# A change to a kernel

A Trainium2 kernel in raw Bass. Each change is traced through the code before it is run; then its result is given, and at the end why.

## The inputs

From the reference program:

~~~python
kernel_name = 'mk_cond_resid_d4_seqx_r2_0bb943'
~~~

The reference program's inputs, by name, type and shape:

~~~text
x: float32 [8, 512, 512]
fside_BxSxS_0: float32 [8, 512, 512]
itok_B_18_1004: int32 [8]
itok_B_0_5: int32 [8]
itok_B_0_8: int32 [8]
itok_B_0_3: int32 [8]
L0_cond_Wq: float32 [512, 512]
L0_cond_bq: float32 [512]
L0_cond_Wk: float32 [512, 512]
L0_cond_bk: float32 [512]
L0_cond_Wv: float32 [512, 512]
L0_cond_bv: float32 [512]
L0_cond_Wo: float32 [512, 512]
L0_cond_bo: float32 [512]
L0_cond_b_prev: float32 [1, 1, 512]
L0_cond_b_self: float32 [1, 1, 512]
L1_cond_braak_embed: float32 [6, 512]
L2_cond_W1: float32 [10, 512, 128]
L2_cond_b1: float32 [10, 128]
L2_cond_W2: float32 [10, 128, 512]
L2_cond_b2: float32 [10, 512]
L2_cond_gamma: float32 [10, 512]
L2_cond_beta: float32 [10, 512]
L3_cond_lora_A: float32 [4, 16, 512]
L3_cond_lora_B: float32 [4, 512, 16]
L3_cond_lang_embed: float32 [4, 512]
~~~

## The kernel

This version passes the check below. Parts that the changes do not touch are left out, as marked.

~~~python
from contextlib import ExitStack
import numpy as np
import concourse.bass as bass
from concourse import mybir
F32 = mybir.dt.float32
F16 = mybir.dt.float16
I32 = mybir.dt.int32
ALU = mybir.AluOpType
ACT = mybir.ActivationFunctionType
AX_X = mybir.AxisListType.X
B, S, D = 8, 512, 512
H, DH = 16, 32
P = 128
NT = S // P
ND = D // P
NG, NJ = H // 4, 4
NSTEP = NG * NT
STAGES, LANGS, A, RLANGS, RANK = 6, 10, 128, 4, 16
SCALE = 1.0 / float(DH) ** 0.5
EPS = 1e-5
WS = 64.0
BIG = 32768.0
def as_pair(value):
    half = np.array([value, value], np.float16)
    return float(half.view(np.float32)[0])
BIG_PAIR, ONE_PAIR = as_pair(BIG), as_pair(1.0)
RS = 1024.0
PS = 1024.0
MASK_ROW = 3 * DH
SHIFT_ROW = MASK_ROW + 1
DMAS_PER_STACK = 3 * NJ * 16
LOW_ROW = 32
LR = 32
NROWS = LOW_ROW + H
def order_mid(tail, head):
# ... lines 36 to 46 left out
    def parts(step):
        return [("PART", n, step) for n in range(PARTS - 1)] + [step]
# ... lines 49 to 59 left out
    for n in range(NT):
        later[f16_at + 2 * n] = [("F16", n)]
    rows = sums = False
    for i, step in enumerate(slots):
        out.append(step)
        out += later.get(i, [])
        if maxima and i >= opens[maxima[0][1]]:
            out.append(maxima.pop(0))
        elif not maxima and not rows:
            out.append(("MROW",))
            rows = True
            late = i + PARTS
        if adapters:
            out += [a for a in (adapters.pop(0),) if a]
        if rows and not sums and i >= late and not adapters:
            out.append(("SROW",))
            sums = True
        if step[0] in ("K", "Q"):
# ... lines 78 to 80 left out
        if step == ("VS", 2):
            later.setdefault(i + PARTS - 1, []).append(("NEG",))
    assert rows and i >= max(later)
    return out + [a for a in adapters if a] + ([] if sums else [("SROW",)])
OPEN = (16, 13, 13, 13)
F16_AFTER = 6
PARTS = 3
WEIGHTS_AT = (("K", 0), ("Q", 1), ("K", 2))
NORMS_AT = (5, 7, 8, 9)
NEWTON = 15
NORM_PIECES = 6
# ... lines 92 to 95 left out
NIN_BANKS = (3, 0, 3, 1)
def plan_banks():
    uses = {k: [] for k in (0, 1, 2, 3, 4, 6)}
    def give(bank, step):
        uses[bank].append(step)
    n = m = 0
    for step in order_mid(False, True):
        if step[0] == "IN":
            give((1, 3)[step[1] % 2], step)
        elif step[0] in ("Q", "K", "KS", "VS", "V"):
# ... lines 106 to 110 left out
        elif step[0] in ("MROW", "SROW"):
# ... lines 112 to 126 left out
    for step in ORDER_L1:
        if step[0] in ring:
            give(ring[step[0]][step[1] % len(ring[step[0]])], step)
    for step in order_mid(True, False):
        if step[0] not in ("NORM", "SCALE", "SQ"):
# ... lines 132 to 134 left out
WHERE, USES = plan_banks()
ADAPTER_BANKS = (2, 3, 0, 1)
def order_last():
    norm = {t: [("NORM", t, n) for n in range(NORM_PIECES)] for t in (0, 2)}
    cut = ORDER_L1.index(("PV1", 1)) + 1
    return ([step for step in ORDER_L1[:cut]]
            + [("X2T", 0), ("P1T", 3), ("HID", 0), ("X2T", 1), ("PV1", 2), ("ADP", 0), ("HID", 1), ("SQ", 0),
               ("PV1", 3), ("ADP", 1), ("SQ", 1), ("X2T", 2)] + norm[0]
            + [("HID", 2), ("X2T", 3), ("SCALE", 0), ("HID", 3), ("X3T", 0), ("SCALE", 1), ("ADP", 2), ("LOW", 0),
               ("X3T", 1), ("SQ", 2), ("ADP", 3), ("LOW", 1), ("SQ", 3)] + norm[2]
            + [("LORA", 0), ("LORA", 1), ("SCALE", 2), ("X3T", 2), ("SCALE", 3), ("LOW", 2), ("X3T", 3),
               ("LORA", 2), ("LOW", 3), ("LORA", 3)])
def plan_last():
    order = [step for step in order_last() if step in WHERE and step[0] != "WO"]
    skip = [step for step in WHERE if step in order or step[0] == "NIN"]
    count = {k: (B - 1) * USES[k] + BEFORE[k] + min([WHERE[step][1] for step in skip if WHERE[step][0] == k]
                                                  + [USES[k]]) for k in USES}
    where = {}
    for step in order:
        k = ADAPTER_BANKS[step[1]] if step in ADAPTER_STEPS else WHERE[step][0]
        where[step] = (k, count[k])
        count[k] += 1
    return where
ADAPTER_STEPS = set(order_mid(True, False))
BEFORE = {k: NIN_BANKS.count(k) + (k == 2) for k in USES}
LAST = plan_last()
def build_program(nc, x, f, len_, stage_, lang_, rlang_, Wq, bq, Wk, bk, Wv, bv, Wo, bo, b_prev, b_self,
                  embed, W1, b1, W2, b2, gamma, beta, lora_A, lora_B, lang_embed, out):
    ctx = ExitStack()
    with ctx:
        def sb(name, shape, dt=F32):
            return ctx.enter_context(nc.sbuf_tensor(name, shape, dt))
        def sem(name):
            return ctx.enter_context(nc.semaphore(name))
# ... lines 169 to 180 left out
        head_rows = sb("head_rows", [NROWS, NG, P], F16)
        tiles_in = sb("tiles_in", [P, NT, D])
        xT = sb("xT", [P, 2, ND, S], F16)
        fT = sb("fT", [P, 2, ND, S], F16)
        f16 = sb("f16", [P, 2, NT, D], F16)
        qk32 = sb("qk32", [P, 3, S])
        half = sb("half", [P, 2, 4, S], F16)
        prod = sb("prod", [P, S])
        KQ = sb("KQ", [P, NJ, NG, 2, S], F16)
        V = sb("V", [P, NT, D])
# ... lines 191 to 203 left out
        p1_both = sb("p1_both", [P, 2, 2, S])
# ... lines 205 to 207 left out
        hT = sb("hT", [P, 2, P])
        y = sb("y", [P, 2, D])
        st = sb("st", [P, 2, 8])
        lowT = sb("lowT", [P, 2, P])
        w1 = sb("w1", [P, ND, A])
        w2 = sb("w2", [P, D])
        b1c = sb("b1c", [P, 1])
        b2r = sb("b2r", [P, D])
        gr = sb("gr", [P, D])
        br = sb("br", [P, D])
        small = sb("small", [LR, D])
        smallb = sb("smallb", [P, ND, RANK])
        smallb4 = sb("smallb4", [P, ND, ND, LR])
        erow = sb("erow", [NT, P])
        lowB = sb("lowB", [P, D])
        idx = sb("idx", [1, 4 * B], I32)
        lens_i = sb("lens_i", [B, 1], I32)
        lens_f = sb("lens_f", [B, 1])
        aT = xT
        p1 = p1_both[:, 0]
        p1T = p1_both[:, 1].bitcast(F16).rearrange("p a (h k n) -> p a h k n", h=2, k=NT)
        spread = p1_both[:].rearrange("p a b n -> p (a b) n")
        norms = q1[0:H]
        head_rows32 = t2[0:NROWS, :].rearrange("p (g n) -> p g n", g=NG)
        W_ORDER = (1, 0, 2, 3)
        x2T, xb, x3T, junk = big[:, 0, 0:2], big[:, 0, 2:4], big[:, 1, 0:2], big[:, 1, 2:4]
        stage32 = [big[:, n].rearrange("p a n -> p (a n)").rearrange("p (a n) -> p a n", a=ND) for n in range(2)]
        stage32 += [x1, V]
        kpos = t1[0:B, :]
        mask16 = vsT[0:B, 0, 0:S // 2].bitcast(F16)
        mask_dram = nc.dram_tensor("mask_rows", (B, S), F16, kind="Internal").ap()
        lone = {k: ctx.enter_context(nc.psum_tensor(f"bank{k}", [P, 512], F32)) for k in range(4)}
        pair = {k: ctx.enter_context(nc.psum_tensor(f"banks{k}", [P, 2, 512], F32)) for k in (4, 6)}
        full = {k: sem(f"full{k}") for k in USES}
        free = {k: sem(f"free{k}") for k in USES}
        def place(step, b):
            if isinstance(b, int) and b == B - 1 and step in LAST:
                return LAST[step]
            k, c = WHERE[step]
            return k, b * USES[k] + (BEFORE[k] + c)
        def bank(step, b=0):
            k = place(step, b)[0]
            return lone[k] if k < 4 else pair[k]
        def tile_of(step, b):
            view = bank(step, b)
            return view[:, 0, :] if len(view.shape) == 3 else view[:, :]
        def wait_free(eng, step, b):
            k, c = place(step, b)
            eng.wait_ge(free[k], c)
        def wait_full(eng, step, b):
            k, c = place(step, b)
            eng.wait_ge(full[k], c + 1)
        def wait_read(eng, step, b):
            k, c = place(step, b)
            eng.wait_ge(free[k], c + 1)
        def done(step, b=0):
            return full[place(step, b)[0]]
        def read(step, b=0):
            return free[place(step, b)[0]]
        vec_in = sem("vec_in")
        bo_in = sem("bo_in")
        idx_in = sem("idx_in")
        len_in = sem("len_in")
        w_in = [sem(f"w_in{n}") for n in range(4)]
        W_HALVES = 2
        vec_hi = sem("vec_hi")
        vec_lo = sem("vec_lo")
        consts = sem("consts")
        sel_ready = sem("sel_ready")
        rows_ready = sem("rows_ready")
        stack_rows = sem("stack_rows")
        w_hi_done = sem("w_hi_done")
        w_lo_done = sem("w_lo_done")
        sums_done = sem("sums_done")
        bias_full = sem("bias_full")
        bias_done = sem("bias_done")
        len_cast = sem("len_cast")
        mask_made = sem("mask_made")
        mask_out = sem("mask_out")
        tile_in = [sem(f"tile_in{n}") for n in range(NT)]
        in_hi = sem("in_hi")
        f_hi = sem("f_hi")
        f_lo = sem("f_lo")
        qk_hi = sem("qk_hi")
        qk_lo = sem("qk_lo")
        stacked = [sem(f"stacked{g}") for g in range(NG)]
        mask_in = sem("mask_in")
        shift_in = sem("shift_in")
        max_done = sem("max_done")
        MAXIMA = H * NT
        self_neg = sem("self_neg")
        self_diff = sem("self_diff")
        self_exp = sem("self_exp")
        den = sem("den")
        norms_done = sem("norms_done")
        norms_hi = sem("norms_hi")
        norms_lo = sem("norms_lo")
        pv_done = sem("pv_done")
        att_f32 = sem("att_f32")
        att_hi = sem("att_hi")
        att_lo = sem("att_lo")
        x_in = sem("x_in")
        prep_in = sem("prep_in")
# ... lines 311 to 329 left out
        def wait_used(eng, n, i):
            g, k = divmod(n, NT)
            if k == NT - 1:
                wait_full(eng, ("PV", g), i)
            else:
                eng.wait_ge(pv_done, i * NG * (NT - 1) + g * (NT - 1) + k + 1)
        in_loop = nc.Block()
        block = ctx.enter_context(in_loop)
        def hi_lo(eng, out_ap, left, right, first=True, last=True, part=None):
            pairs = [(l[lh], r[rh]) for l, r in zip(left, right) for lh, rh in ((0, 0), (1, 0), (0, 1))]
            each = len(pairs) // PARTS
            at = range(len(pairs)) if part is None else range(part * each, (part + 1) * each)
            for n in at:
                mm = eng.matmul(out_ap, pairs[n][0], pairs[n][1], start=(first and n == 0),
                                stop=(last and n == len(pairs) - 1))
            return mm
        @block.gpsimd
        def _(eng):
# ... lines 348 to 358 left out
                    eng.wait_ge(sel_ready, 1 + NG * n + g)
                    eng.affine_select(out=v, in_=v, compare_op=ALU.not_equal, fill=1.0 / RS, base=-g - low,
                                      pattern=[[-NG, NJ], [0, DH]], channel_multiplier=1).then_inc(sel_ready, 1)
            eng.wait_ge(sel_ready, 1 + 2 * NG)
            eng.iota(kpos, pattern=[[1, S]], base=0, channel_multiplier=0,
                     allow_small_or_imprecise_dtypes=True).then_inc(sel_ready, 1)
            eng.wait_ge(sel_ready, 2 + 2 * NG)
            eng.memset(KQ[MASK_ROW:P, :, :, 1, :].bitcast(F32), BIG_PAIR).then_inc(stack_rows, 1)
            eng.memset(KQ[MASK_ROW:P, :, :, 0, :].bitcast(F32), ONE_PAIR).then_inc(stack_rows, 1)
            eng.wait_ge(stack_rows, 2)
            def split(high, low, src, high_done, count, low_done):
                eng.tensor_tensor(high, src, ones[:, 0:1].to_broadcast([P, S]), ALU.mult).then_inc(high_done, 1)
                eng.wait_ge(high_done, count)
                eng.tensor_tensor(low, src, high, ALU.subtract).then_inc(low_done, 1)
            def mid(tail, head, i, order=None):
                b = i + 1 if tail else i
                for step in order or order_mid(tail, head):
                    if step[0] == "F16":
                        n = step[1]
                        wait_full(eng, ("IN", NT + n), b)
                        if tail:
                            wait_full(eng, ("PV1", NT - 1), i)
                        split(f16[:, 0, n, :], f16[:, 1, n, :], tiles_in[:, n, :], f_hi, b * NT + n + 1, f_lo)
                    elif step[0] == "HALF":
                        g, k = step[2], int(step[1] == "K")
                        wait_read(eng, step[1:], b)
                        if g >= 2:
                            eng.wait_ge(stacked[g - 2], b * DMAS_PER_STACK + DMAS_PER_STACK)
                        elif tail:
                            eng.wait_ge(stacked[NG - 2 + g], i * DMAS_PER_STACK + DMAS_PER_STACK)
                        hi = 0 if k else 2
                        split(half[:, g % 2, hi, :], half[:, g % 2, hi + 1, :], qk32[:, 2 if k else g % 2, :],
                              qk_hi, b * 2 * NG + 2 * g + 2 - k, qk_lo)
                    elif step[0] == "X2T":
                        t = step[1]
                        if t >= 2:
                            wait_read(eng, ("ADP", t - 2), i)
                        else:
                            wait_used(eng, NSTEP - 1, i)
                        if t == 0:
                            eng.wait_ge(par_in, i * 96 + 96)
                        wait_read(eng, ("PV1", t), i)
                        eng.tensor_tensor(xb[:, t % 2, :], x1[:, t, :], b2r[:, :], ALU.add).then_inc(xb_done, 1)
                    elif step[0] == "NORM" and step[2] == 0:
                        for t in (step[1], step[1] + 1):
                            wait_full(eng, ("X2T", t), i)
                            eng.wait_ge(xb_done, i * NT + t + 1)
                            eng.tensor_tensor(x1[:, t, :], x1[:, t, :], br[:, :], ALU.add).then_inc(xg_done, 1)
                    elif step[0] == "SCALE":
                        t = step[1]
                        eng.wait_ge(normed, i * NT + t + 1)
                        eng.tensor_tensor(y[:, t % 2, :], y[:, t % 2, :], gr[:, :], ALU.mult).then_inc(scaled, 1)
                        eng.wait_ge(scaled, i * NT + t + 1)
                        eng.wait_ge(xg_done, i * NT + t + 1)
                        eng.tensor_tensor(x1[:, t, :], y[:, t % 2, :], x1[:, t, :], ALU.add).then_inc(x3_done, 1)
            def add_bo(i):
                eng.wait_ge(x_in, i * 16 + 16)
                for t in range(NT):
                    eng.tensor_tensor(x1[:, t, :], x1[:, t, :], bo_rows[:, :], ALU.add).then_inc(x_bo, 1)
            eng.wait_ge(bo_in, 16)
            mid(False, True, 0)
            for i in range(B - 1):
                add_bo(i)
                mid(True, True, i)
            add_bo(B - 1)
            mid(True, False, B - 1, [step for step in order_last() if step in ADAPTER_STEPS])
        @block.sync
        def _(eng):
            def load_weight(n):
                w = (Wk, Wq, Wv, Wo)[n]
                eng.dma_start(stage32[n][:, :, :], w.rearrange("(t p) n -> p t n", p=P)).then_inc(w_in[n], 16)
            def load_tile(n, b):
                src = x if n < NT else f
                t = n % NT
                if isinstance(b, int):
                    rows = src[b, t * P:(t + 1) * P, :]
                else:
                    rows = src[bass.ds(b, 1), t * P:(t + 1) * P, :].rearrange("a p n -> (a p) n")
                eng.dma_start(tiles_in[:, t, :], rows).then_inc(tile_in[t], 16)
            def whole(src, b):
                if isinstance(b, int):
                    return src[b].rearrange("(t p) n -> p t n", p=P)
                return src[bass.ds(b, 1), :, :].rearrange("a (t p) n -> p (a t) n", p=P)
            def mid(tail, head, i, order=None):
                b = i + 1 if tail else i
                for step in order or order_mid(tail, head):
                    if step[0] == "HALF":
                        g, k = step[2], int(step[1] == "K")
                        if g == 0 and k:
                            row = mask_dram[bass.ds(b, 1), :] if tail else mask_dram[b:b + 1, :]
                            if tail:
                                wait_full(eng, ("ST", NG - 1, NT - 1, 1), i)
                            else:
                                eng.wait_ge(stack_rows, 2)
                            eng.dma_start(KQ[MASK_ROW:MASK_ROW + 1, :, :, 0, :].rearrange("o j g n -> o (j g) n"),
                                          row.to_broadcast([H, S]).rearrange("(o h) n -> o h n", o=1)
                                          ).then_inc(mask_in, 16)
                        if not k:
                            eng.wait_ge(qk_lo, b * 2 * NG + 2 * g + 2)
                            for r, parts in enumerate((slice(0, 3, 2), slice(1, 3), slice(0, 4, 3))):
                                for j in range(NJ):
                                    eng.dma_start(KQ[r * DH:(r + 1) * DH, j, g, :, :],
                                                  half[j * DH:(j + 1) * DH, g % 2, parts, :]
                                                  ).then_inc(stacked[g], 16)
                    elif step[0] == "MROW":
                        wait_read(eng, step, b)
                        eng.dma_start(KQ[SHIFT_ROW:SHIFT_ROW + 1, :, :, 1, :].rearrange("o j g n -> o (j g) n"),
                                      shift[:, :]).then_inc(shift_in, 16)
                    elif step[0] == "LORA":
                        t = step[1]
                        wait_read(eng, step, i)
                        if isinstance(i, int):
                            dst = out[i, t * P:(t + 1) * P, :]
                        else:
                            dst = out[bass.ds(i, 1), t * P:(t + 1) * P, :].rearrange("a p n -> (a p) n")
                        eng.dma_start(dst, x1[:, t, :]).then_inc(stored, 16)
# ... lines 475 to 486 left out
                eng.dma_start(w1[:, :, :], W1[bass.ds(lang, 1), :, :].rearrange("a (t p) n -> p (a t) n", p=P)
                              ).then_inc(par_in, 16)
                eng.dma_start(w2[:, :], W2[bass.ds(lang, 1), :, :].rearrange("a p n -> (a p) n")).then_inc(par_in, 16)
                eng.dma_start(b1c[:, :], b1[bass.ds(lang, 1), :].rearrange("a (p o) -> (a p) o", o=1)
                              ).then_inc(par_in, 16)
                for dst, src in ((b2r, b2), (gr, gamma), (br, beta)):
                    eng.dma_start(dst[:, :], src[bass.ds(lang, 1), :].to_broadcast([P, D])).then_inc(par_in, 16)
            def language_row(i):
                rlang = eng.value_load(idx[0:1, bass.ds(i + 2 * B, 1)], min_val=0, max_val=RLANGS - 1)
                wait_read(eng, ("PREPB",), i)
                eng.dma_start(lowB[RANK:RANK + 1, :], lang_embed[bass.ds(rlang, 1), :]).then_inc(emb_in, 16)
            def swap_tiles(i):
                for n in range(NT):
                    wait_full(eng, ("NIN", n), i)
                    load_tile(n + NT, i + 1)
            def prefetch(i):
                for t in range(NT):
                    eng.wait_ge(f_lo, i * NT + t + 1)
                    load_tile(t, i + 1)
            for t in range(NT):
                load_tile(t, 0)
            load_weight(0)
            swap_tiles(-1)
            load_weight(1)
            eng.wait_ge(mask_made, 1)
            eng.dma_start(mask_dram, mask16).then_inc(mask_out, 16)
            eng.dma_start(bo_rows[:, :], bo.rearrange("(a n) -> a n", a=1).to_broadcast([P, D])).then_inc(bo_in, 16)
            for n in (2, 3):
                load_weight(n)
            eng.wait_ge(mask_out, 16)
            eng.wait_ge(idx_in, 48)
            mid(False, True, 0)
            for i in range(B - 1):
                params(i)
                prefetch(i)
                language_row(i)
                swap_tiles(i)
                mid(True, True, i)
            params(B - 1)
            language_row(B - 1)
            mid(True, False, B - 1, [step for step in order_last() if step in ADAPTER_STEPS])
            eng.wait_ge(stored, B * NT * 16)
        @block.scalar
        def _(eng):
            def weight_high(n):
                eng.wait_ge(w_in[n], 16)
                for d in range(0, ND, ND // W_HALVES):
                    at = slice(d, d + ND // W_HALVES)
                    eng.activation(w_hi[:, W_ORDER[n], at, :], stage32[n][:, at, :], ACT.Copy, scale=WS
                                   ).then_inc(w_hi_done, 1)
            def take_high(step, b, big_t):
                n = step[1] % NT
                wait_full(eng, step, b)
                eng.activation(big_t[:, 0, :, n * P:(n + 1) * P], bank(step)[:, :].rearrange("p (t n) -> p t n", t=ND),
                               ACT.Copy).then_inc(in_hi, 1)
            def mid(tail, head, i, order=None):
                b = i + 1 if tail else i
                for step in order or order_mid(tail, head):
# ... lines 545 to 547 left out
                    elif kind in ("Q", "K"):
                        g, k = step[1], int(kind == "K")
                        wait_full(eng, step, b)
                        if not tail and g == 0:
                            eng.wait_ge(bias_done, 2 if k else 3)
                        if k and g >= 1:
                            eng.wait_ge(qk_lo, b * 2 * NG + 2 * g - 1)
                        elif k and tail:
                            eng.wait_ge(qk_lo, b * 2 * NG - 1)
                        elif not k and g >= 2:
                            eng.wait_ge(qk_lo, b * 2 * NG + 2 * g - 2)
                            wait_read(eng, ("KS", g - 2), b)
                        elif not k and tail:
                            eng.wait_ge(qk_lo, i * 2 * NG + 2 * NG - 2 + 2 * g)
                            wait_read(eng, ("KS", NG - 2 + g), i)
                        eng.activation(qk32[:, 2 if k else g % 2, :], bank(step, i)[:, :], ACT.Identity,
                                       bias=(bias_k if k else bias_q)[:, g:g + 1],
                                       scale=1.0 / WS if k else SCALE / WS).then_inc(read(step, i), 1)
                        if not tail and step in WEIGHTS_AT:
                            weight_high(WEIGHTS_AT.index(step) + 1)
                    elif kind == "VS":
# ... lines 569 to 617 left out
            def attention(i):
                wait_free(eng, ("NORMS", 0), i)
                for n in range(NSTEP):
                    g, k = divmod(n, NT)
                    if n >= 2:
                        wait_used(eng, n - 2, i)
                    for u in range(2):
                        step = ("ST", g, k, u)
                        wait_full(eng, step, i)
                        eng.activation(big[:, n % 2, 2 * u:2 * u + 2, :], bank(step)[:, :, :], ACT.Exp
                                       ).then_inc(read(step), 1)
                wait_full(eng, ("PREPB",), i)
                eng.activation(lowB[:, :], lone[2][:, :], ACT.Copy).then_inc(read(("PREPB",)), 1)
                wait_full(eng, ("PREPA",), i)
                eng.activation(ecol[:, :], lone[3][:, 0:NT + ND * LR], ACT.Copy).then_inc(read(("PREPA",)), 1)
            def layer1(i, head, order=ORDER_L1):
                for step in order:
                    kind = step[0]
                    t = step[-1]
                    if kind == "NIN" and head:
                        take_high(step, i, xT)
                    elif kind == "X1T":
                        wait_full(eng, step, i)
                        eng.activation(q1T[:, t % 2, 0, :, :], bank(step, i)[:, :].rearrange("p (t n) -> p t n", t=ND),
                                       ACT.Copy).then_inc(q1_hi, 1)
                    elif kind == "WO":
                        wait_read(eng, ("PREPA",), i)
                        wait_read(eng, step, i)
                        if t >= 2:
                            wait_full(eng, ("X1T", t - 2), i)
                        eng.activation(q1[:, t % 2, :], x1[:, t, :], ACT.Identity, bias=ecol[:, t:t + 1]
                                       ).then_inc(q1_done, 1)
                    elif kind == "S1":
                        eng.wait_ge(max1, i * NT + t + 1)
                        if t >= 2:
                            wait_full(eng, ("P1T", t - 2), i)
                        eng.activation(p1[:, t % 2, :], bank(step, i)[:, :], ACT.Exp, bias=nmax[:, t % 2:t % 2 + 1],
                                       accum_out=rsum[:, t % 2:t % 2 + 1]).then_inc(read(step, i), 1)
                    elif kind == "P1T":
                        wait_full(eng, step, i)
                        if t >= 2:
                            wait_full(eng, ("PV1", t - 2), i)
                        eng.activation(p1T[:, t % 2, 0, :, :], bank(step, i)[:, :].rearrange("p (t n) -> p t n", t=NT),
                                       ACT.Copy, scale=PS).then_inc(p1_hi, 1)
# ... lines 662 to 682 left out
        def _(eng):
# ... lines 684 to 691 left out
            def vectors16():
                both = cols[:, 12:20].rearrange("p (v d) -> p d v", v=2)
                eng.wait_ge(free[2], 1)
                eng.tensor_copy(vec16[:, :, 0, :], both).then_inc(vec_hi, 1)
                eng.wait_ge(vec_hi, 1)
                eng.tensor_tensor(vec16[:, :, 1, :], both, vec16[:, :, 0, :], ALU.subtract).then_inc(vec_lo, 1)
            eng.wait_ge(full[2], 1)
            eng.tensor_copy(cols[:, :], lone[2][:, 0:20]).then_inc(free[2], 1)
            vectors16()
            def mask_and_rows():
                eng.wait_ge(len_in, 16)
                eng.tensor_copy(lens_f[:, :], lens_i[:, :]).then_inc(len_cast, 1)
                eng.wait_ge(len_cast, 1)
                eng.wait_ge(sel_ready, 2 + 2 * NG)
                eng.tensor_scalar(mask16, kpos, lens_f[:, 0:1], -BIG, ALU.is_ge, ALU.mult).then_inc(mask_made, 1)
                eng.tensor_copy(head_rows[:, :, :], head_rows32[:, :, :]).then_inc(rows_ready, 1)
            def weight_low(n):
                for m in range(W_HALVES):
                    at = slice(m * ND // W_HALVES, (m + 1) * ND // W_HALVES)
                    eng.wait_ge(w_hi_done, W_HALVES * n + m + 1)
                    eng.scalar_tensor_tensor(out=w_lo[:, W_ORDER[n], at, :], in0=stage32[n][:, at, :], scalar=WS,
                                             in1=w_hi[:, W_ORDER[n], at, :], op0=ALU.mult, op1=ALU.subtract
                                             ).then_inc(w_lo_done, 1)
            sums = y[:, 0, 0:4 * NG].rearrange("p (n g) -> p n g", n=4)
            def halves(n):
                return pair[4 + 2 * n][:, 0, 0:2 * (2 - n) * NG].rearrange("p (g h v) -> p h v g", g=NG, h=2)
            def biases_k():
                of = halves(0)
                eng.wait_ge(bias_full, 1)
                eng.scalar_tensor_tensor(out=sums[:, 0, :], in0=of[:, 0, 1, :], scalar=1.0 / WS, in1=cols[:, 4:8],
                                         op0=ALU.mult, op1=ALU.add).then_inc(sums_done, 1)
                eng.scalar_tensor_tensor(out=sums[:, 1, :], in0=cols[:, 4:8], scalar=WS, in1=of[:, 0, 0, :],
                                         op0=ALU.mult, op1=ALU.add).then_inc(sums_done, 1)
                eng.wait_ge(sums_done, 2)
                eng.scalar_tensor_tensor(out=bias_k[:, :], in0=of[:, 1, 1, :], scalar=1.0 / WS, in1=sums[:, 0, :],
                                         op0=ALU.mult, op1=ALU.add).then_inc(bias_done, 1)
                eng.tensor_tensor(bias_ks[:, :], of[:, 1, 0, :], sums[:, 1, :], ALU.add).then_inc(bias_done, 1)
            def biases_q():
                of = halves(1)
                eng.wait_ge(bias_full, 2)
                eng.scalar_tensor_tensor(out=sums[:, 2, :], in0=of[:, 0, 0, :], scalar=1.0 / WS, in1=cols[:, 0:4],
                                         op0=ALU.mult, op1=ALU.add).then_inc(sums_done, 1)
                eng.wait_ge(sums_done, 3)
                eng.scalar_tensor_tensor(out=sums[:, 3, :], in0=of[:, 1, 0, :], scalar=1.0 / WS, in1=sums[:, 2, :],
                                         op0=ALU.mult, op1=ALU.add).then_inc(sums_done, 1)
                eng.wait_ge(sums_done, 4)
                eng.tensor_scalar(bias_q[:, :], sums[:, 3, :], SCALE, None, ALU.mult).then_inc(bias_done, 1)
            def take_low(step, b, big_t, high_count):
                n = step[1] % NT
                at = slice(n * P, (n + 1) * P)
                eng.wait_ge(in_hi, high_count)
                eng.tensor_tensor(big_t[:, 1, :, at], bank(step)[:, :].rearrange("p (t n) -> p t n", t=ND),
                                  big_t[:, 0, :, at], ALU.subtract).then_inc(read(step), 1)
            def add_values(step, i):
                t = step[1]
                eng.wait_ge(rec1, i * NT + t + 1)
                wait_full(eng, step, i)
                eng.wait_ge(q1_done, i * NT + t + 1)
                eng.scalar_tensor_tensor(out=x1[:, t, :], in0=tile_of(step, i), scalar=rrec[:, t:t + 1],
                                         in1=x1[:, t, :], op0=ALU.mult, op1=ALU.add).then_inc(read(step, i), 1)
# ... lines 752 to 772 left out
                        op = eng.tensor_scalar(c, c, -0.5, 1.5, ALU.mult, ALU.add)
                    else:
                        op = eng.tensor_tensor(r, r, c, ALU.mult)
                    op.then_inc(newton, 1)
                if piece == NORM_PIECES - 1:
                    eng.wait_ge(newton, base + NEWTON)
                    for n in range(2):
                        eng.tensor_scalar(y[:, n, :], y[:, n, :], st[:, n, 1:2], st[:, n, 4:5], ALU.add, ALU.mult
                                          ).then_inc(normed, 1)
            def mid(tail, head, i, order=None):
                b = i + 1 if tail else i
                for step in order or order_mid(tail, head):
                    kind = step[0]
                    if kind == "IN":
                        take_low(step, b, fT, b * 2 * NT + step[1] + 1)
                    if not tail and step in WEIGHTS_AT:
                        n = WEIGHTS_AT.index(step) + 1
                        if n == 1:
                            biases_k()
                        weight_low(n)
                        if n == 1:
                            biases_q()
                            mask_and_rows()
                    if kind == "PV1":
                        add_values(step, i)
                    elif kind == "KS":
                        g = step[1]
                        wait_full(eng, step, b)
                        wait_read(eng, ("Q", g), b)
                        if g >= 1:
                            wait_full(eng, ("SELF", g - 1), b)
                        elif tail:
                            wait_full(eng, ("SELF", NG - 1), i)
                        eng.scalar_tensor_tensor(out=prod[:, :], in0=bank(step, i)[:, :], scalar=bias_ks[:, g:g + 1],
                                                 in1=qk32[:, g % 2, :], op0=ALU.add, op1=ALU.mult
                                                 ).then_inc(read(step, i), 1)
                    elif kind == "SMAX":
                        _, g, u = step
                        t, q = divmod(u, 2)
                        wait_full(eng, step, b)
                        for j in (2 * q, 2 * q + 1):
                            h = NG * j + g
                            eng.tensor_reduce(nmx[:, t, h:h + 1], bank(step, i)[:, j % 2, :], AX_X, ALU.max,
                                              negate=True).then_inc(max_done, 1)
                    elif kind == "MROW":
# ... lines 818 to 871 left out
            def take_norms(g, i):
                wait_full(eng, ("NORMS", g), i)
                eng.tensor_copy(spread[:, g, :], lone[2][:, :]).then_inc(read(("NORMS", g)), 1)
                wait_full(eng, ("SELFW", g), i)
                wait_read(eng, ("VS", g), i)
                eng.tensor_tensor(vsT[:, g, :], lone[3][:, :], vsT[:, g, :], ALU.mult
                                  ).then_inc(read(("SELFW", g)), 1)
            def finish_group(g, i):
                wait_full(eng, ("PV", g), i)
                wait_read(eng, ("NORMS", g), i)
                eng.tensor_tensor(t1[:, :], bank(("PV", g))[:, :], spread[:, g, :], ALU.mult
                                  ).then_inc(read(("PV", g)), 1)
                wait_read(eng, ("PV", g), i)
                wait_read(eng, ("SELFW", g), i)
                eng.tensor_tensor(t2[:, :], t1[:, :], vsT[:, g, :], ALU.add).then_inc(att_f32, 1)
                eng.wait_ge(att_f32, i * NG + g + 1)
                eng.tensor_scalar(aT[:, 0, g, :], t2[:, :], cols[:, 8 + g:9 + g], None, ALU.add).then_inc(att_hi, 1)
                eng.wait_ge(att_hi, i * NG + g + 1)
                eng.scalar_tensor_tensor(out=aT[:, 1, g, :], in0=t2[:, :], scalar=cols[:, 8 + g:9 + g],
                                         in1=aT[:, 0, g, :], op0=ALU.add, op1=ALU.subtract).then_inc(att_lo, 1)
            def attention(i):
                eng.wait_ge(prep_in, i * 48 + 48)
                for c in range(ND):
                    eng.tensor_copy(smallb4[:, :, c, 0:RANK], smallb[:, :, :]).then_inc(copied, 1)
                take_norms(0, i)
                finish_group(0, i)
                for g in range(1, NG):
                    take_norms(g, i)
                for g in range(1, NG):
                    finish_group(g, i)
            def layer1(i, head, order=ORDER_L1):
                for step in order:
                    kind, t = step[0], step[-1]
                    if kind == "NIN" and head:
                        take_low(step, i, xT, i * 2 * NT + (2 * NT + t + 1))
                    elif kind == "WO":
                        eng.wait_ge(x_bo, i * NT + t + 1)
                        wait_full(eng, step, i)
                        eng.scalar_tensor_tensor(out=x1[:, t, :], in0=bank(step, i)[:, t % 2, :], scalar=1.0 / WS,
                                                 in1=x1[:, t, :], op0=ALU.mult, op1=ALU.add
                                                 ).then_inc(read(step, i), 1)
                    elif kind == "X1T":
                        eng.wait_ge(q1_hi, i * NT + t + 1)
                        eng.tensor_tensor(q1T[:, t % 2, 1, :, :], bank(step, i)[:, :].rearrange("p (t n) -> p t n", t=ND),
                                          q1T[:, t % 2, 0, :, :], ALU.subtract).then_inc(read(step, i), 1)
                    elif kind == "S1":
                        wait_full(eng, step, i)
                        if t >= 2:
                            wait_read(eng, ("S1", t - 2), i)
                        eng.tensor_reduce(nmax[:, t % 2:t % 2 + 1], bank(step, i)[:, :], AX_X, ALU.max,
                                          negate=True).then_inc(max1, 1)
                    elif kind == "P1T":
                        wait_read(eng, ("S1", t), i)
                        eng.tensor_scalar(rrec[:, t:t + 1], rsum[:, t % 2:t % 2 + 1], PS, None, ALU.mult
                                          ).then_inc(sum1, 1)
                        eng.wait_ge(sum1, i * NT + t + 1)
                        eng.reciprocal(rrec[:, t:t + 1], rrec[:, t:t + 1]).then_inc(rec1, 1)
                        eng.wait_ge(p1_hi, i * NT + t + 1)
                        eng.scalar_tensor_tensor(out=p1T[:, t % 2, 1, :, :],
                                                 in0=bank(step, i)[:, :].rearrange("p (t n) -> p t n", t=NT), scalar=PS,
                                                 in1=p1T[:, t % 2, 0, :, :], op0=ALU.mult, op1=ALU.subtract
                                                 ).then_inc(read(step, i), 1)
                    elif kind == "PV1":
                        add_values(step, i)
            for n in range(NT):
                take_low(("NIN", n), -1, xT, n + 1)
            weight_low(0)
            mid(False, True, 0)
            for i in range(B - 1):
                attention(i)
                layer1(i, True)
                mid(True, True, i)
            attention(B - 1)
            for step in order_last():
                if step in ADAPTER_STEPS:
                    mid(True, False, B - 1, [step])
                else:
                    layer1(B - 1, False, [step])
        @block.tensor
        def _(eng):
            eng.wait_ge(sel_ready, 1)
            eng.wait_ge(vec_in, 5 * 16)
            eng.transpose(lone[2][:, 0:20], vecs[:, :], ident[0:20, 0:20]).then_inc(full[2], 1)
            def vector_cols(n):
                m = 2 - n
                w = W_ORDER[n]
                for g in range(NG):
                    at = slice(g * P, (g + 1) * P)
                    col = pair[4 + 2 * n][:, 0, 2 * m * g:2 * m * g + 2 * m]
                    for d in range(ND):
# ... lines 962 to 967 left out
            def weights(w, d, n):
                at = slice(n * P, (n + 1) * P)
                return w_hi[:, w, d, at], w_lo[:, w, d, at]
            def transpose4(step, src, b):
                for d in range(4):
                    mm = eng.transpose(bank(step, b)[:, d * P:(d + 1) * P], src[:, d * P:(d + 1) * P], ident[:, :])
                mm.then_inc(done(step, b), 1)
            def weigh_values(step, i):
                t = step[1]
                if t == 0:
                    eng.wait_ge(f_lo, i * NT + NT)
                wait_read(eng, ("P1T", t), i)
                wait_free(eng, step, i)
                hi_lo(eng, tile_of(step, i), [(p1T[:, t % 2, 0, k, :], p1T[:, t % 2, 1, k, :]) for k in range(NT)],
                      [(f16[:, 0, k, :], f16[:, 1, k, :]) for k in range(NT)]).then_inc(done(step, i), 1)
            def project(step, part, b, first=False):
                kind, g = step
                if part == 0:
                    if first and step == ("VS", 0):
                        eng.wait_ge(w_lo_done, 4 * W_HALVES)
                    if first and step == ("K", 0):
                        eng.wait_ge(vec_lo, 1)
                        eng.wait_ge(w_lo_done, W_HALVES)
                    if first and step == ("Q", 0):
                        eng.wait_ge(w_lo_done, 2 * W_HALVES)
                        vector_cols(1)
                    if step == ("Q", 0):
                        wait_read(eng, ("IN", 2 * NT - 2), b)
                        wait_read(eng, ("IN", 2 * NT - 1), b)
                    wait_free(eng, step, b)
                if kind == "V":
                    at = slice(g * P, (g + 1) * P)
                    left = [(xT[:, 0, d, at], xT[:, 1, d, at]) for d in range(ND)]
                    right = [(w_hi[:, 2, d, :], w_lo[:, 2, d, :]) for d in range(ND)]
                else:
                    src = xT if kind == "K" else fT
                    left = [weights({"Q": 0, "K": 1, "KS": 1, "VS": 2}[kind], d, g) for d in range(ND)]
                    right = [(src[:, 0, d, :], src[:, 1, d, :]) for d in range(ND)]
                return hi_lo(eng, bank(step)[:, :], left, right, part=part)
            def mid(tail, head, i, order=None):
                b = i + 1 if tail else i
                for step in order or order_mid(tail, head):
                    kind = step[0]
                    if kind == "IN":
                        n = step[1] - NT
                        eng.wait_ge(tile_in[n], b * 32 + 32)
                        wait_free(eng, step, b)
                        transpose4(step, tiles_in[:, n, :], i)
                    elif kind == "PART":
                        project(step[2], step[1], b, not tail)
                    elif kind in ("Q", "K", "KS", "VS", "V"):
                        project(step, PARTS - 1, b, not tail).then_inc(done(step, i), 1)
                        if not tail and step == ("K", 0):
                            vector_cols(0)
                    elif kind == "SELF":
                        g = step[1]
                        if g == 0 and not tail:
                            eng.wait_ge(rows_ready, 4 + H)
                        if g == 0:
                            wait_free(eng, step, b)
                        wait_read(eng, ("KS", g), b)
                        for t in range(NT):
                            mm = eng.matmul(lone[3][t * DH:t * DH + H, 0:P], head_cols[:, g, :],
                                            prod[:, t * P:(t + 1) * P], start=(g == 0), stop=(g == NG - 1),
                                            skip_group_check=True)
                        mm.then_inc(done(step, i), 1)
                    elif kind == "SMAX":
                        _, g, u = step
                        t, q = divmod(u, 2)
                        if u == 0:
# ... lines 1038 to 1098 left out
            def scores(n, i):
                g, k = divmod(n, NT)
                for u in range(2):
                    step = ("ST", g, k, u)
                    wait_free(eng, step, i)
                    for j in (2 * u, 2 * u + 1):
                        mm = eng.matmul(bank(step)[:, j % 2, :], KQ[0:SHIFT_ROW + 1, j, g, 0, k * P:(k + 1) * P],
                                        KQ[0:SHIFT_ROW + 1, j, g, 1, :], start=True, stop=True)
                    mm.then_inc(done(step), 1)
# ... lines 1108 to 1120 left out
            def spread_norms(g, i):
                if g == 0:
                    eng.wait_ge(norms_lo, i + 1)
                for n, name in enumerate(("NORMS", "SELFW")):
                    wait_free(eng, (name, g), i)
                    eng.matmul(lone[2 + n][:, :], head_rows[:, g, :], norms16[:, n, :], start=True, stop=True
                               ).then_inc(done((name, g)), 1)
            def small_tables(i):
                eng.wait_ge(copied, i * ND + ND)
                wait_free(eng, ("PREPA",), i)
                wait_free(eng, ("PREPB",), i)
                for d in range(ND):
                    mm = eng.transpose(lone[2][:, d * P:(d + 1) * P],
                                       smallb4[:, d, :, :].rearrange("p c r -> p (c r)"), ident[:, :])
                mm.then_inc(done(("PREPB",)), 1)
                eng.transpose(lone[3][:, 0:NT], erow[:, :], ident[0:NT, 0:NT])
                for d in range(ND):
                    mm = eng.transpose(lone[3][:, NT + d * LR:NT + (d + 1) * LR],
                                       small[:, d * P:(d + 1) * P], ident[0:LR, 0:LR])
                mm.then_inc(done(("PREPA",)), 1)
            def attention(i):
                eng.wait_ge(shift_in, i * 16 + 16)
                scores(0, i)
                for n in range(NSTEP):
                    if n + 1 < NSTEP:
                        scores(n + 1, i)
                    else:
                        layer1(i, False, [("WOP", 0)])
                    values(n, i)
                    if n in NORMS_AT:
                        spread_norms(NORMS_AT.index(n), i)
                    if n == NSTEP - 3:
                        small_tables(i)
            def next_x(step, i):
                n = step[1]
                eng.wait_ge(tile_in[n], i * 32 + 48)
                wait_free(eng, step, i)
                transpose4(step, tiles_in[:, n, :], i)
            def layer1(i, head, order=ORDER_L1):
                for step in order:
                    kind, t = step[0], step[-1]
                    if kind == "NIN" and head:
                        next_x(step, i)
                    elif kind == "WOP":
                        at = slice(t * P, (t + 1) * P)
                        if t == 0:
                            eng.wait_ge(att_lo, i * NG + NG - 1)
                        wait_free(eng, ("WO", t - t % 2), i)
                        hi_lo(eng, bank(("WO", t))[:, t % 2, :],
                              [(aT[:, 0, g, at], aT[:, 1, g, at]) for g in range(NG - 1)],
                              [(w_hi[:, 3, g, :], w_lo[:, 3, g, :]) for g in range(NG - 1)], last=False)
                    elif kind == "WO":
                        g, at = NG - 1, slice(t * P, (t + 1) * P)
                        if t == 0:
                            eng.wait_ge(att_lo, i * NG + NG)
                        hi_lo(eng, bank(step, i)[:, t % 2, :], [(aT[:, 0, g, at], aT[:, 1, g, at])],
                              [(w_hi[:, 3, g, :], w_lo[:, 3, g, :])], first=False).then_inc(done(step, i), 1)
                    elif kind == "X1T":
                        eng.wait_ge(q1_done, i * NT + t + 1)
                        wait_free(eng, step, i)
                        transpose4(step, q1[:, t % 2, :], i)
                    elif kind == "S1":
                        wait_read(eng, ("X1T", t), i)
                        wait_free(eng, step, i)
                        hi_lo(eng, bank(step, i)[:, :],
                              [(q1T[:, t % 2, 0, d, :], q1T[:, t % 2, 1, d, :]) for d in range(ND)],
                              [(fT[:, 0, d, :], fT[:, 1, d, :]) for d in range(ND)]).then_inc(done(step, i), 1)
                    elif kind == "P1T":
                        wait_read(eng, ("S1", t), i)
                        wait_free(eng, step, i)
                        transpose4(step, p1[:, t % 2, :], i)
                    elif kind == "PV1":
                        weigh_values(step, i)
# ... lines 1194 to 1207 left out
_INS = ['x', 'fside_BxSxS_0', 'itok_B_18_1004', 'itok_B_0_5', 'itok_B_0_8', 'itok_B_0_3',
# ... lines 1209 to 1212 left out
_OUTS = [((B, S, D), 'float32')]
def kernel(**inputs):
# ... lines 1215 to 1220 left out
    for name in _INS:
        a = _np.ascontiguousarray(inputs[name])
        arrays[f"in_{name}_dram"] = a
        args.append(nc.dram_tensor(f"in_{name}_dram", a.shape, _mybir.dt.from_np(a.dtype), kind="ExternalInput").ap())
    for n, (shape, dtype) in enumerate(_OUTS):
        dt = _mybir.dt.from_np(_np.dtype(dtype))
        args.append(nc.dram_tensor(f"out_{n}_dram", shape, dt, kind="ExternalOutput").ap())
# ... lines 1228 to 1232 left out
~~~

## The check

Each version is built for the chip and then run in the instruction-level simulator with its race detector on. The run must end, and the outputs must be finite and agree with the reference within bounds. A version can fail by a data race, a semaphore race, a deadlock, NaN or inf, wrong values, a read of memory that it has not written, or a refusal by the build. The simulator fills memory that was never written with NaN and refuses most reads of bytes that still belong to an earlier tile.

## Change 1, to the kernel above

~~~diff
--- before.py
+++ after.py
@@ -227,6 +227,7 @@
         p1 = p1_both[:, 0]
         p1T = p1_both[:, 1].bitcast(F16).rearrange("p a (h k n) -> p a h k n", h=2, k=NT)
         spread = p1_both[:].rearrange("p a b n -> p (a b) n")
+        f_tiles = [spread] + [tiles_in] * (B - 1)
         norms = q1[0:H]
         head_rows32 = t2[0:NROWS, :].rearrange("p (g n) -> p g n", g=NG)
         W_ORDER = (1, 0, 2, 3)
@@ -285,6 +286,7 @@
         mask_made = sem("mask_made")
         mask_out = sem("mask_out")
         tile_in = [sem(f"tile_in{n}") for n in range(NT)]
+        f0_in = [sem(f"f0_in{n}") for n in range(NT)]
         in_hi = sem("in_hi")
         f_hi = sem("f_hi")
         f_lo = sem("f_lo")
@@ -378,7 +380,7 @@
                         wait_full(eng, ("IN", NT + n), b)
                         if tail:
                             wait_full(eng, ("PV1", NT - 1), i)
-                        split(f16[:, 0, n, :], f16[:, 1, n, :], tiles_in[:, n, :], f_hi, b * NT + n + 1, f_lo)
+                        split(f16[:, 0, n, :], f16[:, 1, n, :], f_tiles[b][:, n, :], f_hi, b * NT + n + 1, f_lo)
                     elif step[0] == "HALF":
                         g, k = step[2], int(step[1] == "K")
                         wait_read(eng, step[1:], b)
@@ -434,7 +436,10 @@
                     rows = src[b, t * P:(t + 1) * P, :]
                 else:
                     rows = src[bass.ds(b, 1), t * P:(t + 1) * P, :].rearrange("a p n -> (a p) n")
-                eng.dma_start(tiles_in[:, t, :], rows).then_inc(tile_in[t], 16)
+                if n >= NT and b == 0:
+                    eng.dma_start(f_tiles[0][:, t, :], rows).then_inc(f0_in[t], 16)
+                else:
+                    eng.dma_start(tiles_in[:, t, :], rows).then_inc(tile_in[t], 16)
             def whole(src, b):
                 if isinstance(b, int):
                     return src[b].rearrange("(t p) n -> p t n", p=P)
@@ -506,13 +511,13 @@
             for t in range(NT):
                 load_tile(t, 0)
             load_weight(0)
-            swap_tiles(-1)
-            load_weight(1)
+            for t in range(NT):
+                load_tile(NT + t, 0)
+            for n in range(1, 4):
+                load_weight(n)
             eng.wait_ge(mask_made, 1)
             eng.dma_start(mask_dram, mask16).then_inc(mask_out, 16)
             eng.dma_start(bo_rows[:, :], bo.rearrange("(a n) -> a n", a=1).to_broadcast([P, D])).then_inc(bo_in, 16)
-            for n in (2, 3):
-                load_weight(n)
             eng.wait_ge(mask_out, 16)
             eng.wait_ge(idx_in, 48)
             mid(False, True, 0)
@@ -792,7 +797,6 @@
                         weight_low(n)
                         if n == 1:
                             biases_q()
-                            mask_and_rows()
                     if kind == "PV1":
                         add_values(step, i)
                     elif kind == "KS":
@@ -893,6 +897,8 @@
                 eng.wait_ge(prep_in, i * 48 + 48)
                 for c in range(ND):
                     eng.tensor_copy(smallb4[:, :, c, 0:RANK], smallb[:, :, :]).then_inc(copied, 1)
+                if i == 0:
+                    eng.wait_ge(f_lo, NT)
                 take_norms(0, i)
                 finish_group(0, i)
                 for g in range(1, NG):
@@ -936,6 +942,7 @@
             for n in range(NT):
                 take_low(("NIN", n), -1, xT, n + 1)
             weight_low(0)
+            mask_and_rows()
             mid(False, True, 0)
             for i in range(B - 1):
                 attention(i)
@@ -1010,9 +1017,12 @@
                     kind = step[0]
                     if kind == "IN":
                         n = step[1] - NT
-                        eng.wait_ge(tile_in[n], b * 32 + 32)
+                        if b == 0:
+                            eng.wait_ge(f0_in[n], 16)
+                        else:
+                            eng.wait_ge(tile_in[n], b * 32 + 16)
                         wait_free(eng, step, b)
-                        transpose4(step, tiles_in[:, n, :], i)
+                        transpose4(step, f_tiles[b][:, n, :], i)
                     elif kind == "PART":
                         project(step[2], step[1], b, not tail)
                     elif kind in ("Q", "K", "KS", "VS", "V"):
@@ -1153,7 +1163,7 @@
                         small_tables(i)
             def next_x(step, i):
                 n = step[1]
-                eng.wait_ge(tile_in[n], i * 32 + 48)
+                eng.wait_ge(tile_in[n], 16 if i < 0 else i * 32 + 32)
                 wait_free(eng, step, i)
                 transpose4(step, tiles_in[:, n, :], i)
             def layer1(i, head, order=ORDER_L1):
~~~

### Trace

1. Hunks in order.
 - New name `f_tiles`, a list of 8: entry 0 is `spread` (all of `p1_both`), the others `tiles_in`.
 - Four new semaphores `f0_in[0..3]`.
 - Pool F16 split reads `f_tiles[b]`.
 - SP `load_tile` sends f of batch 0 to `spread` with `f0_in[t]`.
 - SP start: `swap_tiles(-1)` replaced by four direct loads; weights 1 to 3 issued before the `mask_made` wait.
 - DVE: `mask_and_rows()` moved from inside mid to before it.
 - DVE `attention`: at i = 0 a wait `f_lo >= NT`.
 - PE IN: waits `f0_in[n] >= 16` for b = 0, else `tile_in[n] >= b*32+16`; source `f_tiles[b]`.
 - PE `next_x`: 16 for i < 0, else `i*32+32`.

2. Shape and index of `f_tiles`. `p1_both` is [128, 2, 2, 512] F32, so `spread` is [128, 4, 512], the shape of `tiles_in`. `f_tiles[0][:, n, :]` is [128, 512], and `transpose4` cuts it at 128. Every i is a Python int, so b is too. Head mids run b = 0 and then b = 1..7 (i = 0..6), within 8 entries. The last mid has i = 7, b = 8; would `f_tiles[8]` be evaluated? Only an IN or F16 step evaluates it, and that call has head False. `order_mid` is partly left out, but `NROWS`-style head work has no batch 8: the old wait there would have been `tile_in >= 288` while SP supplied at most 256, so such a step would already have hung the passing kernel. The steps are absent.

3. Counts on `tile_in[t]`. Now x0 raises it to 16, x1 (`prefetch(0)`) to 32, f1 (`swap_tiles(0)`) to 48, x2 to 64, f2 to 80. `next_x(-1)` needs 16; `next_x(0)` needs 32; IN b = 1 needs 48; `next_x(1)` needs 64; IN b = 2 needs 80. Middle: i = 3 needs 128 for x4, and x4 raises to 16 + 3*32 + 16 = 128. Last: `next_x(6)` needs 224, IN b = 7 needs 240, the final total. All agree. `f0_in[t]` has one DMA of 16 and one wait of 16.

4. Can two DMAs on one `tile_in[t]` overlap and fill each other's wait? The DMA page of the Trainium skill warns of precisely this sharing. x1 is issued after `f_lo >= t+1`; the Pool split behind it waited for IN(t) full, and PE put IN after its NIN transposes, which waited for 16. f1 is issued after `wait_full(("NIN", n), 0)`, behind the wait for 32. x2 is issued after `f_lo >= 4+t+1`, behind IN b = 1 and its 48. Each predecessor is fully consumed before the next issue.

5. Overwriting `tiles_in` at `prefetch(0)`. The old explicit NIN(-1) waits on SP are gone. Does x1 overtake the transposes of x0? IN(4+t) is later than all NIN(-1) transposes on PE, and the Trainium skill's tensor engine page states that matmuls start and complete in program order. Further, `take_low` for NIN read the banks after ACT had seen their full counts, before DVE's mid. The chain PE, Pool `wait_full`, `f_lo`, SP covers the write.

6. Who writes `spread` before its first reads? The f0 DMAs do, and PE waits on `f0_in[n]`. Pool does not wait on `f0_in`, but waits `wait_full(eng, ("IN", NT + n), b)`, and that PE transpose followed the `f0_in` wait. The data has landed for both readers. The transpose source is F32 SBUF as before, and so is the Pool operand.

7. Who overwrites `spread` while f0 is still wanted? First is DVE `take_norms(0, 0)`, writing `spread[:, 0, :]`. The added `eng.wait_ge(f_lo, NT)` holds it until four low splits are finished. Each low split starts after its own high split (`high_done`), so both Pool reads of all four tiles are over, and the PE reads were over before them. `take_norms(1..3)` follow on DVE. The Pool page warns that the cores do not wait for each other across instructions, but an increment fires only at all-core completion, so count 4 includes the fourth; the earlier ones contribute the other three counts.

8. ACT also writes these bytes: `p1` at S1 and `p1T` at P1T. S1 waits on `max1`, raised by DVE in `layer1`, after DVE's attention and hence after the `f_lo` wait. P1T waits for PE's transposes, which wait for S1 reads. Both lie after. DVE's low half of `p1T` is later in the same way. Steps MROW and SROW of DVE are left out; the printed names give no write of `p1_both` in mid.

9. Can the new `f_lo` wait lock? It needs the Pool F16 steps of mid(False, True, 0). These need IN full from PE mid and, through `HALF`, DMAs of SP mid. None of these depends on DVE attention(0). `prefetch(0)` already awaited `f_lo` up to 4 before reusing the tiles. It ends.

10. `mask_and_rows` earlier. It waits `len_in` 16 and `sel_ready >= 2 + 2*NG` = 10. Pool reaches 10 at the iota, before `bo_in`, so the Pool side needs nothing from this DVE step. Then `mask_made`, SP mask DMA, `bo_rows` DMA, `bo_in`, Pool mid: acyclic. Where the `len_in` DMA is issued is in left-out lines. `kpos` lies in `t1`, `mask16` in `vsT`, `head_rows32` in `t2`; the first printed later DVE writers are in attention. For the ACT write of `vsT` at VS against the mask DMA's read, the mask DMA keeps its wait and completion semaphore, and VS 0 needs `w_lo_done` 8. Previously weight 3 was issued behind the mask DMA.
 
11. Does that earlier weight issue remove an order through `w_lo_done`? `mask_made` is now earlier on DVE than all `weight_low(1..3)`, so DVE's write of `vsT` stays before VS. Only the DMA read remains, with `mask_out` as its signal as before.

12. Weights 1 to 3 go to `big[:, 1]`, `x1`, `V`, distinct from `spread` and `tiles_in`. ACT high waits `w_in[n]`, each its own semaphore; DVE low waits `w_hi_done`. The V step's write and `add_bo`'s use of `x1` come after those readers under unchanged waits. An initial scratch use of these buffers would be in left-out lines; none is printed. `biases_k` and `biases_q` use `y` and `cols`, untouched by the move.

13. Four semaphores are added; no SBUF is added.

14. Weighing: no count disagrees, no new cycle appears, and both readers of f0 have landed data. The riskiest new access is DVE's first write of `spread` against Pool's late split of f0, closed by `eng.wait_ge(f_lo, NT)`. What stays open is the guard of `vsT` and initial aliases. The forecast is that the version passes.

Verdict before the run: it passes the check (chance of passing: 85 in 100).

### Result

The version passed the check. It also gave the right result on a Trainium2 chip.

## Why change 1 passed

A near version failed with a data race:

~~~text
RaceCondition: Single-core race (core 0)
WRITE(p1_both) without proper synchronization with prior op READ(p1_both) which is Pool instruction #39, but this WRITE is only synchronized with Pool instructions through #37.
Prior Instruction I-139 :  PL TensorTensor wait:S[f_hi]>=1 out=[dt.float16@f16_set+2048:[[4096, 128], [1, 512]]] in=[dt.float32@p1_both_set:[[2048, 128], [1, 512]], dt.float16@f16_set:[[4096, 128], [1, 512]]] op=AluOpType.subtract  update:S[f_lo]++1
Current Instruction I-5265 : DVE TensorCopy wait:S[full2]>=2 out=[dt.float32@p1_both_set:[[2048, 128], [1, 512]]] in=[dt.float32@bank2_set:[[512, 128], [1, 512]]]  update:S[free2]++1
~~~

From that version to this one:

~~~diff
--- before.py
+++ after.py
@@ -898,4 +898,6 @@
                 for c in range(ND):
                     eng.tensor_copy(smallb4[:, :, c, 0:RANK], smallb[:, :, :]).then_inc(copied, 1)
+                if i == 0:
+                    eng.wait_ge(f_lo, NT)
                 take_norms(0, i)
                 finish_group(0, i)
~~~

The riskiest place is the reuse of `p1_both`. The change loads f of batch 0 into `f_tiles[0]`, which is `spread`, a view of `p1_both`. Pool's `split` reads it twice for each tile, while DVE's `take_norms(0, 0)` writes `spread[:, 0, :]` with a `tensor_copy`. That copy's other wait, `wait_full(eng, ("NORMS", g), i)`, follows PE work and does not cover Pool's subtract.

The near version shows this. DVE I-5265, waiting only on `full2`, writes `p1_both` while Pool I-139, the subtract that raises `f_lo`, is Pool instruction #39; the write is synchronized with Pool only through #37. The lines that differ are `if i == 0:` and `eng.wait_ge(f_lo, NT)`. Each split raises `f_lo` once, and batch 0 has NT = 4 splits, so the value 4 needs all four subtracts. Each subtract first waits `eng.wait_ge(high_done, count)`, so the high-half reads are finished too. PE's reads finished earlier, because Pool waits for `("IN", NT + n)`. Later batches use `tiles_in`, so i = 0 is enough. The rule comes from the message and the code: a write needs a wait that covers the earlier read on another engine.

The trace in hindsight. The forecast was right. Step 7 decided it: it named the DVE write of `spread`, and closed it with the added `f_lo` wait. The near version's race confirms that the wait is needed. The counts of step 3 recompute: x takes `tile_in` to 16 for b = 0 and, through `prefetch`, to 32b for b = 1 to 7, and f takes it to 32b+16 for b = 1 to 7; so x1 gives 32, f1 48, x4 128, x7 224, f7 240. Step 2's 288 and 256 for the old code also hold. Step 10's 2 + 2*4 = 10 holds. 

Steps 2, 7, 8, 10 and 12 rested partly on left-out lines. The pass settles, for the simulator, the doubts about `vsT`, the early scratch buffers and the `len_in` order.

To carry over. When a load is moved into a buffer borrowed from a later phase, list every engine that reads the borrowed bytes and check that the next writer waits on a count reached only after the last of those reads, including the second read of a two-instruction split.
